# A change to a kernel

A Trainium2 kernel in Tile for eight cores. Each change is traced through the code before it is run; then its result is given, and at the end why.

## The inputs

From the reference program:

~~~python
kernel_name = 'mk_conv_seq_d2_conv_nchw256_258f44'
~~~

The reference program's inputs, by name, type and shape, before any split over the cores:

~~~text
x: bfloat16 [4, 256, 64, 64]
L0_conv_theta_w: bfloat16 [128, 256]
L0_conv_theta_b: bfloat16 [128]
L0_conv_phi_w: bfloat16 [128, 256]
L0_conv_phi_b: bfloat16 [128]
L0_conv_g_w: bfloat16 [128, 256]
L0_conv_g_b: bfloat16 [128]
L0_conv_w_w: bfloat16 [256, 128]
L0_conv_w_b: bfloat16 [256]
L0_conv_gamma: bfloat16 [256]
L0_conv_beta: bfloat16 [256]
L1_conv_theta_w: bfloat16 [32, 256]
L1_conv_theta_b: bfloat16 [32]
L1_conv_phi_w: bfloat16 [32, 256]
L1_conv_phi_b: bfloat16 [32]
L1_conv_g_w: bfloat16 [128, 256]
L1_conv_g_b: bfloat16 [128]
L1_conv_out_w: bfloat16 [256, 128]
L1_conv_out_b: bfloat16 [256]
L1_conv_gamma: bfloat16 [1]
~~~

## The kernel

This version passes the check below.

~~~python
from concourse import mybir
import concourse.bass as bass
from concourse.libnrt import logical_to_physical_core_id, PhysicalAddress, get_dma_mask_from_physical
AF = mybir.ActivationFunctionType
ALU = mybir.AluOpType
AX = mybir.AxisListType
BF = mybir.dt.bfloat16
F32 = mybir.dt.float32
NCH = 8
CW = 256
HALF = 2048.0
FULL = 4096.0
SHIFT = 45.0
def input_shard_spec():
    return {"x": (("core_a", "core_b"), None, "hbm", None)}
def _route(arm, dst_rank):
    r = arm.logical % 8
    base = arm.logical - r
    node = base + dst_rank
    dst = PhysicalAddress.from_phys(logical_to_physical_core_id(node % 128, node // 128, trn_type="TRN2"))
    mask = get_dma_mask_from_physical(arm.pa.phys, dst.phys)
    return dst, mask
def kernel(tc, ins, outs):
    nc = tc.nc
    with tc.sbuf_pool(name="sb", bufs=1) as pool, tc.psum_pool(name="ps", bufs=1) as pp:
        with tc.manual_schedule():
            _body(tc, nc, ins, outs, pool, pp)
def _body(tc, nc, ins, outs, pool, pp):
    out = outs[0]
    def T(shape, dt, name):
        return pool.tile(shape, dt, name=name)
    turn = {}
    def P(tag, shape, dt=F32):
        base, n, step = {"E": (0, 4, 1), "S": (0, 2, 2), "C": (4, 2, 1), "D": (6, 2, 1), "X": (0, 4, 1)}[tag]
        i = turn.get(tag, 0)
        turn[tag] = i + 1
        off = (base + (i % n) * step) * 2048
        return pp.tile(shape, dt, offset=off, bufs=1, name="ps_" + tag)
    def B(bank, shape, dt=F32):
        return pp.tile(shape, dt, offset=bank * 2048, bufs=1, name=f"ps_{bank}")
    V, A, G_, PE, SP = nc.vector, nc.scalar, nc.gpsimd, nc.tensor, nc.sync
    xx = T([128, 2, 2048], BF, "xx")
    xin = ins["x"][0].rearrange("(k p) a b -> p k (a b)", p=128)
    A.dma_start(out=xx[:, :, 256:512], in_=xin[:, :, 256:512])
    for lo, hi in ((0, 256), (512, 1024), (1024, 1536), (1536, 2048)):
        SP.dma_start(out=xx[:, :, lo:hi], in_=xin[:, :, lo:hi])
    wnat = T([128, 3, 256], BF, "wnat")
    for i, nm in enumerate(["phi", "g", "theta"]):
        SP.dma_start(out=wnat[:, i, :], in_=ins[f"L0_conv_{nm}_w"][:, :])
    wonat = T([128, 2, 128], BF, "wonat")
    SP.dma_start(out=wonat[:], in_=ins["L0_conv_w_w"].rearrange("(h p) i -> p h i", p=128))
    g1nat = T([128, 256], BF, "g1nat")
    SP.dma_start(out=g1nat[:], in_=ins["L1_conv_g_w"][:, :])
    ownat = T([128, 2, 128], BF, "ownat")
    SP.dma_start(out=ownat[:], in_=ins["L1_conv_out_w"].rearrange("(h p) i -> p h i", p=128))
    pid = SP.partition_id()
    A.preload_act_table_set("natural_log_exp_and_others")
    rowb = T([1, 2, 128], BF, "rowb")
    A.dma_start(out=rowb[:, 0, :], in_=ins["L0_conv_phi_b"].rearrange("(o c) -> o c", o=1))
    A.dma_start(out=rowb[:, 1, :], in_=ins["L0_conv_g_b"].rearrange("(o c) -> o c", o=1))
    ident = T([128, 128], BF, "ident")
    idf = T([128, 128], BF, "idf")
    V.memset(idf[:], 0.0)
    G_.affine_select(out=ident[:], in_=idf[:], compare_op=ALU.not_equal, fill=1.0, base=0,
                     pattern=[[-1, 128]], channel_multiplier=1)
    epsc = T([128, 1], F32, "epsc")
    V.memset(epsc[:], 1e-5)
    rowf = T([1, 2, 128], F32, "rowf")
    V.memset(rowf[:], 0.0)
    shf = T([128, 1], F32, "shf")
    V.memset(shf[:], -SHIFT)
    XT = T([128, 16, 257], BF, "XT")
    V.memset(XT[:, :, 256:257], 1.0)
    ones = T([128, 1], F32, "ones")
    V.memset(ones[:], 1.0)
    w1nat = T([96, 2, 256], BF, "w1nat")
    G_.memset(w1nat[:], 0.0)
    colb = T([128, 9], BF, "colb")
    tb1 = T([128, 1], BF, "tb1")
    G_.memset(tb1[:], 0.0)
    for i, nm in enumerate(["theta", "phi"]):
        for e in range(2):
            G_.dma_start(out=w1nat[64 * e:64 * e + 32, i, :], in_=ins[f"L1_conv_{nm}_w"][:, :])
    G_.dma_start(out=colb[:, 0:1], in_=ins["L0_conv_theta_b"].rearrange("(c o) -> c o", o=1))
    G_.dma_start(out=colb[:, 1:3], in_=ins["L0_conv_gamma"].rearrange("(h c) -> c h", h=2), allow_slow_non_contiguous=True)
    G_.dma_start(out=colb[:, 8:9], in_=ins["L1_conv_gamma"].rearrange("(o c) -> o c", o=1).broadcast_to([128, 1]))
    G_.dma_start(out=colb[:, 3:5], in_=ins["L0_conv_beta"].rearrange("(h c) -> c h", h=2), allow_slow_non_contiguous=True)
    G_.dma_start(out=colb[:, 5:6], in_=ins["L1_conv_g_b"].rearrange("(c o) -> c o", o=1))
    G_.dma_start(out=colb[:, 6:8], in_=ins["L1_conv_out_b"].rearrange("(h c) -> c h", h=2), allow_slow_non_contiguous=True)
    G_.dma_start(out=tb1[0:32, :], in_=ins["L1_conv_theta_b"].rearrange("(c o) -> c o", o=1))
    G_.dma_start(out=tb1[64:96, :], in_=ins["L1_conv_theta_b"].rearrange("(c o) -> c o", o=1))
    colf = T([128, 9], F32, "colf")
    tb1f = T([128, 1], F32, "tb1f")
    gT = T([128, 4, 132], BF, "gT")
    NM = T([128, 2, 97], BF, "NM")
    gamf = colf[:, 8:9]
    G_.tensor_scalar(rowf[:, 0, :], rowb[:, 0, :], HALF, None, ALU.mult)
    G_.memset(gT[:, :, 128:132], 1.0)
    G_.tensor_copy(colf[:], colb[:])
    G_.tensor_copy(tb1f[:], tb1[:])
    kt_rx = T([128, 128], BF, "kt_rx")
    st_rx = T([128, 8, 4], F32, "st_rx")
    phi_rx = T([96, 512], BF, "phi_rx")
    g_rx = T([128, 4, 132], BF, "g_rx")
    ok_rx = T([128, 8, 1], F32, "ok_rx")
    orx = [T([128, 8, 2, CW], BF, f"orx{k}") for k in range(NCH)]
    orx2 = [T([128, 8, 2, CW], BF, f"orx2_{k}") for k in range(NCH)]
    shared = [kt_rx, st_rx, phi_rx, g_rx, ok_rx] + orx + orx2
    with tc.collective(replica_groups=[list(range(8))], shared_outs=[s[:] for s in shared], sems=6 + 2 * NCH) as cc:
        def pair_send(dst_ap, src_ap, sem):
            for arm in tc.SwitchCoreId([mybir.EngineType.Pool], n=256):
                dst, mask = _route(arm, (arm.logical % 8) ^ 1)
                cc.remote_dma(dst_ap, src_ap, remote_sem=cc.sems[sem], pid=dst.pnc, routing_id=dst.rid,
                              dma_engine_mask=mask)
                cc.wait_inc(cc.sems[sem], bin(mask).count("1"), acquire=[dst_ap])
        def ctile(shape, dt=F32):
            return P("C", shape, dt)
        def dtile(shape, dt=F32):
            return P("D", shape, dt)
        def stile(shape, dt=F32):
            return P("S", shape, dt)
        def etile(shape, dt=F32):
            return P("E", shape, dt)
        wu = dtile([128, 128], BF)
        for _ in range(16):
            PE.transpose(wu[:], ident[:], ident[:])
        WT = T([128, 2, 384], BF, "WT")
        WoT = T([128, 256], BF, "WoT")
        outT = T([128, 256], BF, "outT")
        W1T = T([128, 2, 320], BF, "W1T")
        GG = []
        def xpose(q):
            ta = P("X", [128, 3, 256], BF)
            tb = P("X", [128, 1, 256], BF)
            for i in range(4):
                for k in range(2):
                    nt = q * 4 + i
                    dst = ta[:, i, k * 128:(k + 1) * 128] if i < 3 else tb[:, 0, k * 128:(k + 1) * 128]
                    PE.transpose(dst, xx[:, k, nt * 128:(nt + 1) * 128], ident[:])
            V.tensor_copy(XT[:, q * 4:q * 4 + 3, 0:256], ta[:])
            A.activation(out=XT[:, q * 4 + 3:q * 4 + 4, 0:256], in_=tb[:], func=AF.Copy)
        def gram(q):
            if q == 0:
                GG.append(ctile([128, 512]))
                GG.append(ctile([128, 512]))
            for i in range(4):
                nt = q * 4 + i
                PE.matmul(GG[0][:, 0:257], lhsT=XT[:, nt, 0:128], rhs=XT[:, nt, :], start=(nt == 0), stop=(nt == 15))
                PE.matmul(GG[1][:, 0:129], lhsT=XT[:, nt, 128:256], rhs=XT[:, nt, 128:257], start=(nt == 0), stop=(nt == 15))
        xpose(0)
        xpose(1)
        gram(0)
        xpose(2)
        gram(1)
        xpose(3)
        for k in range(2):
            wp = dtile([128, 3, 128], BF)
            for i in range(3):
                PE.transpose(wp[:, i, :], wnat[:, i, k * 128:(k + 1) * 128], ident[:])
            A.activation(out=WT[:, k, :], in_=wp[:].rearrange("p a b -> p (a b)"), func=AF.Copy)
        gram(2)
        wp = dtile([128, 2, 128], BF)
        for h in range(2):
            PE.transpose(wp[:, h, :], wonat[:, h, :], ident[:])
        A.activation(out=WoT[:], in_=wp[:].rearrange("p a b -> p (a b)"), func=AF.Copy)
        gram(3)
        G = T([128, 257], BF, "G")
        Gb = T([128, 257], BF, "Gb")
        G10 = T([128, 128], BF, "G10")
        A.activation(out=Gb[:, 128:257], in_=GG[1][:, 0:129], func=AF.Copy)
        V.tensor_copy(G[:], GG[0][:, 0:257])
        th0 = T([128, 2048], BF, "th0")
        thps = {}
        def theta0(q, ks=(0, 1)):
            if 0 in ks:
                thps[q] = etile([128, 512])
            tp = thps[q]
            for k in ks:
                PE.matmul(tp[:], lhsT=WT[:, k, 256:384], rhs=xx[:, k, q * 512:(q + 1) * 512], start=(k == 0), stop=(k == 1))
        def theta0_evac(q):
            A.activation(out=th0[:, q * 512:(q + 1) * 512], in_=thps[q][:], func=AF.Copy)
        scol = [G[:, 256:257], Gb[:, 256:257]]
        gblk = [[G[:, 0:128], G10[:]], [G[:, 128:256], Gb[:, 128:256]]]
        theta0(0)
        gtr = dtile([128, 128], BF)
        PE.transpose(gtr[:], G[:, 128:256], ident[:])
        A.activation(out=G10[:], in_=gtr[:], func=AF.Copy)
        theta0_evac(0)
        U = T([128, 2, 128], BF, "U")
        Uth = T([128, 2, 128], BF, "Uth")
        Up = dtile([128, 2, 128])
        def u_mm(dst, m, k, col):
            PE.matmul(dst[:, m, :], lhsT=gblk[m][k], rhs=WT[:, k, col:col + 128], start=(k == 0), stop=(k == 1))
        vps = ctile([1, 256])
        for k in range(2):
            PE.matmul(vps[:], lhsT=scol[k], rhs=WT[:, k, 0:256], start=(k == 0), stop=(k == 1))
        u_mm(Up, 1, 0, 0)
        u_mm(Up, 1, 1, 0)
        u_mm(Up, 0, 0, 0)
        u_mm(Up, 0, 1, 0)
        v2 = T([1, 256], BF, "v2")
        V.tensor_tensor(v2[:], vps[:], rowf[:].rearrange("p a b -> p (a b)"), ALU.add)
        A.activation(out=U[:], in_=Up[:], func=AF.Copy)
        theta0(1)
        theta0_evac(1)
        ktp = ctile([128, 128])
        for k in range(2):
            PE.matmul(ktp[:], lhsT=WT[:, k, 128:256], rhs=U[:, k, :], start=(k == 0), stop=False)
        PE.matmul(ktp[:], lhsT=rowb[:, 1, :], rhs=v2[:, 0:128], start=False, stop=False)
        PE.matmul(ktp[:], lhsT=v2[:, 128:256], rhs=rowb[:, 0, :], start=False, stop=True)
        KT = T([128, 128], BF, "KT")
        V.tensor_scalar(KT[:], ktp[:], 1.0 / FULL, None, ALU.mult)
        pair_send(kt_rx[:], KT[:], 0)
        vtp = ctile([1, 128])
        for k in range(2):
            PE.matmul(vtp[:], lhsT=scol[k], rhs=WT[:, k, 256:384], start=(k == 0), stop=(k == 1))
        Ut = dtile([128, 2, 128])
        for m in range(2):
            for k in range(2):
                u_mm(Ut, m, k, 256)
        A.activation(out=Uth[:], in_=Ut[:], func=AF.Copy)
        vtn = T([1, 128], BF, "vtn")
        vth = T([1, 128], BF, "vth")
        V.tensor_scalar(vtn[:], vtp[:], -1.0 / HALF, None, ALU.mult)
        V.tensor_copy(vth[:], vtp[:])
        mps = ctile([128, 1])
        for k in range(2):
            PE.matmul(mps[:], lhsT=WT[:, k, 256:384], rhs=scol[k], start=(k == 0), stop=(k == 1))
        muc = T([128, 1], BF, "muc")
        V.scalar_tensor_tensor(muc[:], mps[:], 1.0 / HALF, colf[:, 0:1], ALU.mult, ALU.add)
        Pps = dtile([128, 256])
        PE.matmul(Pps[:], lhsT=KT[:], rhs=WoT[:], start=True, stop=False)
        theta0(2)
        theta0_evac(2)
        theta0(3)
        theta0_evac(3)
        ttp = ctile([128, 128])
        for k in range(2):
            PE.matmul(ttp[:], lhsT=WT[:, k, 256:384], rhs=Uth[:, k, :], start=(k == 0), stop=False)
        PE.matmul(ttp[:], lhsT=vth[:], rhs=vtn[:], start=False, stop=True)
        Tc = T([128, 128], BF, "Tc")
        V.tensor_scalar(Tc[:], ttp[:], 1.0 / (8.0 * HALF), None, ALU.mult)
        def w1(k):
            wp = ctile([128, 320], BF)
            for i in range(2):
                PE.transpose(wp[:, i * 224:i * 224 + 96], w1nat[:, i, k * 128:(k + 1) * 128], ident[0:96, 0:96])
            PE.transpose(wp[:, 96:224], g1nat[:, k * 128:(k + 1) * 128], ident[:])
            V.tensor_copy(W1T[:, k, :], wp[:])
        w1(0)
        w1(1)
        phps = []
        gps = {}
        def phi_first(q):
            phps.append(etile([128, 512]))
            for k in range(2):
                PE.matmul(phps[q][0:96, :], lhsT=W1T[:, k, 224:320], rhs=xx[:, k, q * 512:(q + 1) * 512], start=(k == 0), stop=False)
        def g_first(q, bank):
            gps[q] = B(bank, [128, 512])
            for k in range(2):
                PE.matmul(gps[q][:], lhsT=W1T[:, k, 96:224], rhs=xx[:, k, q * 512:(q + 1) * 512], start=(k == 0), stop=False)
        phi_first(0)
        PE.matmul(Pps[:], lhsT=kt_rx[:], rhs=WoT[:], start=False, stop=True)
        Pb = T([128, 256], BF, "Pb")
        V.tensor_copy(Pb[:], Pps[:])
        PTps = dtile([128, 2, 128])
        for h in range(2):
            PE.matmul(PTps[:, h, :], lhsT=WoT[:, h * 128:(h + 1) * 128], rhs=KT[:], start=True, stop=False)
            PE.matmul(PTps[:, h, :], lhsT=WoT[:, h * 128:(h + 1) * 128], rhs=kt_rx[:], start=False, stop=True)
        PT = T([128, 2, 128], BF, "PT")
        A.activation(out=PT[:], in_=PTps[:], func=AF.Copy)
        phi_first(1)
        mub = ctile([128, 4])
        for h in range(2):
            PE.matmul(mub[:, h:h + 1], lhsT=Pb[:, h * 128:(h + 1) * 128], rhs=muc[:], start=True, stop=True)
            PE.matmul(mub[:, 2 + h:3 + h], lhsT=Pb[:, h * 128:(h + 1) * 128], rhs=colb[:, 0:1], start=True, stop=True)
        tpp = dtile([128, 2, 128])
        for h in range(2):
            PE.matmul(tpp[:, h, :], lhsT=Pb[:, h * 128:(h + 1) * 128], rhs=Tc[:], start=True, stop=True)
        phi_first(2)
        stat = T([128, 4], F32, "stat")
        mub_s = T([128, 2], F32, "mub_s")
        ptbs = T([128, 2], F32, "ptbs")
        A.activation(out=mub_s[:], in_=mub[:, 0:2], func=AF.Square, scale=0.3535533905932738)
        A.activation(out=stat[:, 2:4], in_=mub[:, 0:2], func=AF.Copy, scale=0.125)
        A.activation(out=ptbs[:], in_=mub[:, 2:4], func=AF.Copy)
        scr = T([128, 128], BF, "scr")
        qc = T([128, 2], F32, "qc")
        for h in range(2):
            V.scalar_tensor_tensor(scr[:], tpp[:, h, :], 1.0, PT[:, h, :], ALU.mult, ALU.mult, accum_out=qc[:, h:h + 1])
        V.tensor_tensor(stat[:, 0:2], qc[:], mub_s[:], ALU.add)
        inc = cc.remote_dma_broadcast_einops(st_rx[:], stat[:], remote_sem=cc.sems[1], repeat="R p f -> S p R f")
        cc.wait_inc(cc.sems[1], inc, acquire=[st_rx[:]])
        wp = B(7, [128, 2, 128], BF)
        for h in range(2):
            PE.transpose(wp[:, h, :], ownat[:, h, :], ident[:])
        phi_first(3)
        g_first(0, 4)
        g_first(1, 5)
        g_first(2, 6)
        bs = T([128, 4], F32, "bs")
        V.tensor_reduce(bs[:], st_rx[:].rearrange("p r f -> p f r"), axis=AX.X, op=ALU.add)
        nms = T([128, 2], F32, "nms")
        V.scalar_tensor_tensor(nms[:], bs[:, 2:4], -1.0, bs[:, 2:4], ALU.mult, ALU.mult)
        var = T([128, 2], F32, "var")
        for h in range(2):
            V.tensor_scalar(var[:, h:h + 1], bs[:, h:h + 1], nms[:, h:h + 1], 0.0, ALU.add, ALU.max)
        lnv = T([128, 2], F32, "lnv")
        rstd = T([128, 2], F32, "rstd")
        A.activation(out=lnv[:], in_=var[:], func=AF.Ln, bias=epsc[:])
        A.activation(out=rstd[:], in_=lnv[:], func=AF.Exp, scale=-0.5)
        A.activation(out=outT[:], in_=wp[:].rearrange("p a b -> p (a b)"), func=AF.Copy, scale=gamf)
        PTs = T([128, 2, 128], BF, "PTs")
        for h in range(2):
            V.tensor_scalar(PTs[:, h, :], PT[:, h, :], rstd[:, h:h + 1], colf[:, 1 + h:2 + h], ALU.mult, ALU.mult)
        dco = T([128, 2], F32, "dco")
        scl = T([128, 2], F32, "scl")
        dcb = T([128, 2], BF, "dcb")
        G_.tensor_tensor(scl[:], rstd[:], colf[:, 1:3], ALU.mult)
        G_.tensor_tensor(dco[:], ptbs[:], bs[:, 2:4], ALU.subtract)
        G_.tensor_tensor(dco[:], dco[:], scl[:], ALU.mult)
        G_.tensor_tensor(dco[:], dco[:], colf[:, 3:5], ALU.add)
        G_.tensor_copy(dcb[:], dco[:])
        Qp = B(7, [128, 320])
        Qa = T([128, 320], BF, "Qa")
        for h in range(2):
            PE.matmul(Qp[:, 224:320], lhsT=PTs[:, h, :], rhs=W1T[:, h, 224:320], start=(h == 0), stop=(h == 1))
        for h in range(2):
            PE.matmul(Qp[:, 0:224], lhsT=PTs[:, h, :], rhs=W1T[:, h, 0:224], start=(h == 0), stop=(h == 1))
        V.tensor_copy(Qa[:, 224:320], Qp[:, 224:320])
        V.tensor_copy(Qa[:, 0:224], Qp[:, 0:224])
        phi = T([96, 512], BF, "phi")
        pev = [T([128, 512], BF, f"pev{i}") for i in range(5)]
        pev4 = pev[4]
        pmx = [T([128, 256], BF, f"pmx{i}") for i in range(5)]
        def pool_psum(dst, src):
            V.tensor_reduce(dst.rearrange("p (y x) -> p y x", y=4),
                            src.rearrange("p (y dy x dx) -> p y x dy dx", y=4, dy=2, dx=2), axis=AX.XY, op=ALU.max)
        def phi_second(q):
            PE.matmul(phps[q][0:96, :], lhsT=Qa[:, 224:320], rhs=th0[:, q * 512:(q + 1) * 512], start=False, stop=True)
        csum = T([96, 1], F32, "csum")
        negc = T([96, 1], F32, "negc")
        pho = T([97, 512], BF, "pho")
        phr = T([97, 512], BF, "phr")
        def pool_a(i, np_):
            v = pev[i][0:np_].rearrange("p (y dy r) -> p y dy r", y=4, dy=2)
            V.tensor_tensor(pmx[i][0:np_].rearrange("p (y r) -> p y r", y=4), v[:, :, 0, :], v[:, :, 1, :], ALU.max)
        def pool_b(dst, i, np_):
            w = pmx[i][0:np_].rearrange("p (r dx) -> p r dx", dx=2)
            V.tensor_tensor(dst, w[:, :, 0], w[:, :, 1], ALU.max)
        def pool_p(i, src, np_):
            v = src.rearrange("p (y dy r) -> p y dy r", y=4, dy=2)
            G_.tensor_tensor(pmx[i][0:np_].rearrange("p (y r) -> p y r", y=4), v[:, :, 0, :], v[:, :, 1, :], ALU.max)
        def g_second(q):
            PE.matmul(gps[q][:], lhsT=Qa[:, 96:224], rhs=th0[:, q * 512:(q + 1) * 512], start=False, stop=True)
        for q in range(4):
            phi_second(q)
        A.activation(out=pev[0][0:96, :], in_=phps[1][0:96, :], func=AF.Copy)
        pool_psum(phi[:, 0:128], phps[0][0:96, :])
        A.activation(out=pev[1][0:96, :], in_=phps[2][0:96, :], func=AF.Copy)
        V.tensor_reduce(csum[:], phi[:, 0:128], axis=AX.X, op=ALU.add)
        pool_a(0, 96)
        V.tensor_scalar(negc[:], csum[:], -1.0 / 128.0, None, ALU.mult)
        pool_b(phi[:, 128:256], 0, 96)
        pool_a(1, 96)
        pool_b(phi[:, 256:384], 1, 96)
        pool_psum(phi[:, 384:512], phps[3][0:96, :])
        pair_send(phi_rx[:], phi[:], 2)
        V.tensor_scalar(pho[0:96, :], phi[:], negc[:], None, ALU.add)
        gpl = T([128, 512], BF, "gpl")
        tha = T([97, 2048], BF, "tha")
        def theta_mm(dst, lo, hi):
            for k in range(2):
                PE.matmul(dst, lhsT=W1T[:, k, 0:96], rhs=xx[:, k, lo:hi], start=(k == 0), stop=False)
            PE.matmul(dst, lhsT=Qa[:, 0:96], rhs=th0[:, lo:hi], start=False, stop=True)
        def theta(lo, hi, eng):
            tp = ctile([128, 512])
            src, dst = tp[0:96, 0:hi - lo], tha[0:96, lo:hi]
            theta_mm(src, lo, hi)
            if eng is V:
                V.tensor_scalar(dst, src, thb[:], None, ALU.add)
            else:
                A.activation(out=dst, in_=src, func=AF.Identity, bias=thb[:])
        g_second(0)
        cps = B(7, [128, 2 + CW])
        for k in range(2):
            PE.matmul(cps[0:96, 0:1], lhsT=W1T[:, k, 0:96], rhs=dcb[:, k:k + 1], start=(k == 0), stop=(k == 1))
        for k in range(2):
            PE.matmul(cps[:, 1:2], lhsT=W1T[:, k, 96:224], rhs=dcb[:, k:k + 1], start=(k == 0), stop=(k == 1))
        theta_mm(cps[0:96, 2:2 + CW], 0, CW)
        g_second(1)
        g_second(2)
        gps[3] = B(3, [128, 512])
        for k in range(2):
            PE.matmul(gps[3][:], lhsT=W1T[:, k, 96:224], rhs=xx[:, k, 1536:2048], start=(k == 0), stop=False)
        g_second(3)
        thb = T([96, 1], F32, "thb")
        gbc = T([128, 1], BF, "gbc")
        A.activation(out=pev[2][:], in_=gps[0][:], func=AF.Copy)
        A.activation(out=thb[:], in_=cps[0:96, 0:1], func=AF.Identity, bias=tb1f[0:96, :])
        A.activation(out=tha[0:96, 0:CW], in_=cps[0:96, 2:2 + CW], func=AF.Identity, bias=thb[:])
        A.activation(out=pev[3][:], in_=gps[2][:], func=AF.Copy)
        A.activation(out=pev4[:], in_=gps[3][:], func=AF.Copy)
        A.activation(out=gbc[:], in_=cps[:, 1:2], func=AF.Identity, bias=colf[:, 5:6])
        pool_a(2, 128)
        pool_b(gpl[:, 0:128], 2, 128)
        pool_psum(gpl[:, 128:256], gps[1][:])
        pool_a(3, 128)
        pool_b(gpl[:, 256:384], 3, 128)
        V.tensor_scalar(phr[0:96, :], phi_rx[:], negc[:], None, ALU.add)
        pool_a(4, 128)
        pool_b(gpl[:, 384:512], 4, 128)
        Psc = T([128, 256], BF, "Psc")
        fpss = T([128, 2], F32, "fpss")
        fin = T([128, 2], F32, "fin")
        def final_bias():
            for h in range(2):
                PE.matmul(fps[:, h:h + 1], lhsT=outT[:, h * 128:(h + 1) * 128], rhs=gbc[:], start=True, stop=True)
            V.tensor_copy(fpss[:], fps[:])
            G_.tensor_scalar(fin[:], colf[:, 6:8], gamf, None, ALU.mult)
            G_.tensor_tensor(fin[:], fin[:], fpss[:], ALU.add)
            G_.tensor_tensor(fin[:], fin[:], dco[:], ALU.add)
        mx = T([128, 4], F32, "mx")
        rl = T([128, NCH, 2], F32, "rl")
        PTl = [T([128, 2, 4, CW], BF, f"PTl{i}") for i in range(2)]
        att = [T([128, 2, 128], BF, f"att{i}") for i in range(2)]
        attT = [T([128, CW], BF, f"attT{i}") for i in range(2)]
        ot = [T([128, 2, CW], BF, f"ot{i}") for i in range(NCH)]
        keys = [pho, phr]
        vals = [gT, g_rx]
        def logits(c, hf, rows=32):
            s = stile([128, 2, 2, CW])
            for u in range(2):
                for e in range(2):
                    rg = 64 * e
                    jt = 2 * u + e
                    PE.matmul(s[:, e, u, :], lhsT=keys[hf][rg:rg + rows, jt * 128:(jt + 1) * 128],
                              rhs=tha[rg:rg + rows, c * CW:(c + 1) * CW], start=True, stop=True)
            return s
        def expo(c, hf, s, bias):
            kw = {"bias": bias} if bias is not None else {}
            A.activation(out=PTl[c % 2][:, hf], in_=s[:].rearrange("p e u i -> p (e u) i"), func=AF.Exp, **kw)
        apss = {}
        def pv(c):
            for t in range(2):
                ap_ = apss[c, t] = ctile([128, 132])
                n = 0
                for hf in range(2):
                    for sl in range(4):
                        jt = 2 * (sl % 2) + sl // 2
                        PE.matmul(ap_[:, 0:129], lhsT=PTl[c % 2][:, hf, sl, t * 128:(t + 1) * 128],
                                  rhs=vals[hf][:, jt, 0:129], start=(n == 0), stop=(n == 7))
                        n += 1
                V.reciprocal(rl[:, c, t:t + 1], ap_[:, 128:129])
                V.tensor_scalar(att[c % 2][:, t, :], ap_[:, 0:128], rl[:, c, t:t + 1], None, ALU.mult)
        ops = {}
        def out_first(c):
            ops[c] = dtile([128, 2, CW])
        def tpose(c):
            tp = dtile([128, 2, 128], BF)
            for t in range(2):
                PE.transpose(tp[:, t, :], att[c % 2][:, t, :], ident[:])
            V.tensor_copy(attT[c % 2][:], tp[:].rearrange("p t c -> p (t c)"))
        def out_mm(c, h, last):
            if not last:
                PE.matmul(ops[c][:, h, :], lhsT=Psc[:, h * 128:(h + 1) * 128], rhs=th0[:, c * CW:(c + 1) * CW], start=True, stop=False)
            else:
                PE.matmul(ops[c][:, h, :], lhsT=outT[:, h * 128:(h + 1) * 128], rhs=attT[c % 2][:], start=False, stop=True)
        def out_evac(c):
            for h in range(2):
                V.scalar_tensor_tensor(ot[c][:, h, :], ops[c][:, h, :], fin[:, h:h + 1], xx[:, h, c * CW:(c + 1) * CW], ALU.add, ALU.add)
        def send(c, slow=False):
            for arm in tc.SwitchCoreId([mybir.EngineType.Pool], n=256):
                r = arm.logical % 8
                if r == 0:
                    if not slow:
                        cc.wait_inc(cc.sems[4 + c], 3 * 16, acquire=[orx[c][:, 1:4]])
                        cc.wait_inc(cc.sems[4 + NCH + c], 4 * 8, acquire=[orx[c][:, 4:8]])
                    continue
                dst, mask = _route(arm, 0)
                sem = 5 + 2 * NCH if slow else 4 + c + (0 if r < 4 else NCH)
                cc.remote_dma((orx2 if slow else orx)[c][:, r, :, :], ot[c][:], remote_sem=cc.sems[sem], pid=dst.pnc,
                              routing_id=dst.rid, dma_engine_mask=mask)
        def stores(rx):
            ov = out.rearrange("b (h p) y x -> p b h (y x)", p=128)
            with tc.If(pid == 0):
                for c in range(NCH):
                    for r in range(8):
                        b, hf = r // 2, r % 2
                        src = ot[c][:] if r == 0 else rx[c][:, r, :, :]
                        SP.dma_start(out=ov[:, b, :, hf * 2048 + c * CW:hf * 2048 + (c + 1) * CW], in_=src)
        s0 = logits(0, 0)
        expo(0, 0, s0, shf[:])
        theta(CW, 512, V)
        gtp = dtile([128, 4, 128], BF)
        for q in range(4):
            PE.transpose(gtp[:, q, :], gpl[:, q * 128:(q + 1) * 128], ident[:])
        V.tensor_copy(gT[:, :, 0:128], gtp[:])
        pair_send(g_rx[:], gT[:], 3)
        s1 = logits(0, 1)
        expo(0, 1, s1, shf[:])
        pst = dtile([128, 256], BF)
        for h in range(2):
            PE.transpose(pst[:, h * 128:(h + 1) * 128], PTs[:, h, :], ident[:])
        V.tensor_copy(Psc[:], pst[:])
        theta(512, 1024, V)
        fps = dtile([128, 2])
        final_bias()
        theta(1024, 1536, V)
        theta(1536, 2048, V)
        s0 = logits(1, 0)
        s1 = logits(1, 1)
        for c in range(1, NCH + 1):
            pv(c - 1)
            if c < NCH:
                expo(c, 0, s0, shf[:])
            if c + 1 < NCH:
                s0 = logits(c + 1, 0)
            out_first(c - 1)
            for h in range(1):
                out_mm(c - 1, h, False)
            tpose(c - 1)
            if c < NCH:
                expo(c, 1, s1, shf[:])
            if c + 1 < NCH:
                s1 = logits(c + 1, 1)
            out_mm(c - 1, 0, True)
            out_mm(c - 1, 1, False)
            out_mm(c - 1, 1, True)
            out_evac(c - 1)
            send(c - 1)
        stores(orx)
        okt = T([128, 2 * NCH], F32, "okt")
        okc = T([128, 1], F32, "okc")
        rlv = rl[:].rearrange("p c t -> p (c t)")
        V.tensor_scalar(okt[:], rlv, 1e-30, None, ALU.is_gt)
        V.scalar_tensor_tensor(okt[:], rlv, 1e28, okt[:], ALU.is_lt, ALU.mult, accum_out=okc[:])
        inc = cc.remote_dma_broadcast_einops(ok_rx[:], okc[:], remote_sem=cc.sems[4 + 2 * NCH], repeat="R p f -> S p R f")
        cc.wait_inc(cc.sems[4 + 2 * NCH], inc, acquire=[ok_rx[:]])
        okp = ctile([1, 8])
        PE.matmul(okp[:], lhsT=ones[:], rhs=ok_rx[:].rearrange("p r f -> p (r f)"), start=True, stop=True)
        oks = T([1, 1], F32, "oks")
        V.tensor_reduce(oks[:], okp[:], axis=AX.X, op=ALU.add)
        bad = T([1, 1], mybir.dt.int32, "bad")
        V.tensor_scalar(bad[:], oks[:], 8.0 * 128 * 2 * NCH - 0.5, None, ALU.is_lt)
        redo = nc.values_load(bad[0:1, 0:1], min_val=0, max_val=1)
        with tc.If(redo):
            G_.memset(NM[:], 0.0)
            for t in (pho, phr):
                G_.memset(t[32:33, :], 1.0)
                G_.memset(t[96:97, :], 1.0)
            for c in range(NCH):
                for t in range(2):
                    s = stile([128, 2, 512])
                    for hf in range(2):
                        PE.matmul(s[:, hf, :], lhsT=tha[0:32, c * CW + t * 128:c * CW + (t + 1) * 128], rhs=keys[hf][0:32, :], start=True, stop=True)
                    V.tensor_reduce(mx[:, t:t + 1], s[:].rearrange("p f j -> p (f j)"), axis=AX.X, op=ALU.max)
                for e in range(2):
                    V.tensor_scalar(NM[:, :, 32 + 64 * e:33 + 64 * e], mx[:, 0:2].unsqueeze(2), -1.0, None, ALU.mult)
                np_ = dtile([128, 2, 128], BF)
                for t in range(2):
                    PE.transpose(np_[0:97, t, :], NM[:, t, :], ident[:])
                npv = np_[:].rearrange("p t c -> p (t c)")
                for rr in (32, 96):
                    V.tensor_copy(tha[rr:rr + 1, c * CW:(c + 1) * CW], npv[rr:rr + 1, :])
                for hf in range(2):
                    expo(c, hf, logits(c, hf, 33), None)
                pv(c)
                tpose(c)
                out_first(c)
                for h in range(2):
                    out_mm(c, h, False)
                    out_mm(c, h, True)
                out_evac(c)
                send(c, slow=True)
            for arm in tc.SwitchCoreId([mybir.EngineType.Pool], n=256):
                if arm.logical % 8 == 0:
                    cc.wait_inc(cc.sems[5 + 2 * NCH], NCH * (3 * 16 + 4 * 8), acquire=[o[:, 1:8] for o in orx2])
            stores(orx2)
~~~

## The check

Each version is built for the chip and then run in the instruction-level simulator with its race detector on. The run must end, and the outputs must be finite and agree with the reference within bounds. A version can fail by a data race, a semaphore race, a deadlock, NaN or inf, wrong values, a read of memory that it has not written, or a refusal by the build. The simulator fills memory that was never written with NaN and refuses most reads of bytes that still belong to an earlier tile. Tile gives a tile its slot at its first write; tiles of one tag take their slots in the order in which the code first writes them, while other ready work may be reordered; a deadlock over slots is found when the kernel is built. The race detector takes semaphore waits and drains, with what follows from them, as order. Queue order serves between TensorE's matmuls and transposes, except in the row-tile case below; on another engine it does not order a compute instruction's write after an earlier compute instruction's read, whatever the distance. It also counts as data races, when nothing orders them, two engines on one PSUM bank and 32-partition quadrant, reads included; two matmuls from different row tiles of one tiling mode into one bank and quadrant; and two Pool instructions in which different Q7 cores both read or both write the same 16 partitions, the cores being counted from each operand's start partition. A wait on an engine's compute instruction covers its earlier compute instructions. Most reads of SBUF or PSUM bytes last written under another tensor's name are refused, padding included.

## Change 1, to the kernel above

~~~diff
--- before.py
+++ after.py
@@ -179,13 +179,31 @@
                 PE.matmul(tp[:], lhsT=WT[:, k, 256:384], rhs=xx[:, k, q * 512:(q + 1) * 512], start=(k == 0), stop=(k == 1))
         def theta0_evac(q):
             A.activation(out=th0[:, q * 512:(q + 1) * 512], in_=thps[q][:], func=AF.Copy)
+        def w1(k):
+            wp = P("X", [128, 320], BF)
+            for i in range(2):
+                PE.transpose(wp[:, i * 224:i * 224 + 96], w1nat[:, i, k * 128:(k + 1) * 128], ident[0:96, 0:96])
+            PE.transpose(wp[:, 96:224], g1nat[:, k * 128:(k + 1) * 128], ident[:])
+            V.tensor_copy(W1T[:, k, :], wp[:])
+        phps = []
+        gps = {}
+        def phi_first(q):
+            phps.append(etile([128, 512]))
+            for k in range(2):
+                PE.matmul(phps[q][0:96, :], lhsT=W1T[:, k, 224:320], rhs=xx[:, k, q * 512:(q + 1) * 512], start=(k == 0), stop=False)
+        def g_first(q, bank):
+            gps[q] = B(bank, [128, 512])
+            for k in range(2):
+                PE.matmul(gps[q][:], lhsT=W1T[:, k, 96:224], rhs=xx[:, k, q * 512:(q + 1) * 512], start=(k == 0), stop=False)
+        def g_second(q):
+            PE.matmul(gps[q][:], lhsT=Qtg[:, 96:224], rhs=th0[:, q * 512:(q + 1) * 512], start=False, stop=True)
         scol = [G[:, 256:257], Gb[:, 256:257]]
         gblk = [[G[:, 0:128], G10[:]], [G[:, 128:256], Gb[:, 128:256]]]
-        theta0(0)
+        w1(0)
+        w1(1)
         gtr = dtile([128, 128], BF)
         PE.transpose(gtr[:], G[:, 128:256], ident[:])
         A.activation(out=G10[:], in_=gtr[:], func=AF.Copy)
-        theta0_evac(0)
         U = T([128, 2, 128], BF, "U")
         Uth = T([128, 2, 128], BF, "Uth")
         Up = dtile([128, 2, 128])
@@ -201,8 +219,8 @@
         v2 = T([1, 256], BF, "v2")
         V.tensor_tensor(v2[:], vps[:], rowf[:].rearrange("p a b -> p (a b)"), ALU.add)
         A.activation(out=U[:], in_=Up[:], func=AF.Copy)
-        theta0(1)
-        theta0_evac(1)
+        theta0(0)
+        theta0_evac(0)
         ktp = ctile([128, 128])
         for k in range(2):
             PE.matmul(ktp[:], lhsT=WT[:, k, 128:256], rhs=U[:, k, :], start=(k == 0), stop=False)
@@ -230,35 +248,15 @@
         V.scalar_tensor_tensor(muc[:], mps[:], 1.0 / HALF, colf[:, 0:1], ALU.mult, ALU.add)
         Pps = dtile([128, 256])
         PE.matmul(Pps[:], lhsT=KT[:], rhs=WoT[:], start=True, stop=False)
-        theta0(2)
-        theta0_evac(2)
-        theta0(3)
-        theta0_evac(3)
+        theta0(1)
+        theta0_evac(1)
         ttp = ctile([128, 128])
         for k in range(2):
             PE.matmul(ttp[:], lhsT=WT[:, k, 256:384], rhs=Uth[:, k, :], start=(k == 0), stop=False)
         PE.matmul(ttp[:], lhsT=vth[:], rhs=vtn[:], start=False, stop=True)
+        theta0(2, (0,))
         Tc = T([128, 128], BF, "Tc")
         V.tensor_scalar(Tc[:], ttp[:], 1.0 / (8.0 * HALF), None, ALU.mult)
-        def w1(k):
-            wp = ctile([128, 320], BF)
-            for i in range(2):
-                PE.transpose(wp[:, i * 224:i * 224 + 96], w1nat[:, i, k * 128:(k + 1) * 128], ident[0:96, 0:96])
-            PE.transpose(wp[:, 96:224], g1nat[:, k * 128:(k + 1) * 128], ident[:])
-            V.tensor_copy(W1T[:, k, :], wp[:])
-        w1(0)
-        w1(1)
-        phps = []
-        gps = {}
-        def phi_first(q):
-            phps.append(etile([128, 512]))
-            for k in range(2):
-                PE.matmul(phps[q][0:96, :], lhsT=W1T[:, k, 224:320], rhs=xx[:, k, q * 512:(q + 1) * 512], start=(k == 0), stop=False)
-        def g_first(q, bank):
-            gps[q] = B(bank, [128, 512])
-            for k in range(2):
-                PE.matmul(gps[q][:], lhsT=W1T[:, k, 96:224], rhs=xx[:, k, q * 512:(q + 1) * 512], start=(k == 0), stop=False)
-        phi_first(0)
         PE.matmul(Pps[:], lhsT=kt_rx[:], rhs=WoT[:], start=False, stop=True)
         Pb = T([128, 256], BF, "Pb")
         V.tensor_copy(Pb[:], Pps[:])
@@ -268,7 +266,7 @@
             PE.matmul(PTps[:, h, :], lhsT=WoT[:, h * 128:(h + 1) * 128], rhs=kt_rx[:], start=False, stop=True)
         PT = T([128, 2, 128], BF, "PT")
         A.activation(out=PT[:], in_=PTps[:], func=AF.Copy)
-        phi_first(1)
+        theta0(2, (1,))
         mub = ctile([128, 4])
         for h in range(2):
             PE.matmul(mub[:, h:h + 1], lhsT=Pb[:, h * 128:(h + 1) * 128], rhs=muc[:], start=True, stop=True)
@@ -276,7 +274,7 @@
         tpp = dtile([128, 2, 128])
         for h in range(2):
             PE.matmul(tpp[:, h, :], lhsT=Pb[:, h * 128:(h + 1) * 128], rhs=Tc[:], start=True, stop=True)
-        phi_first(2)
+        theta0(3)
         stat = T([128, 4], F32, "stat")
         mub_s = T([128, 2], F32, "mub_s")
         ptbs = T([128, 2], F32, "ptbs")
@@ -290,13 +288,16 @@
         V.tensor_tensor(stat[:, 0:2], qc[:], mub_s[:], ALU.add)
         inc = cc.remote_dma_broadcast_einops(st_rx[:], stat[:], remote_sem=cc.sems[1], repeat="R p f -> S p R f")
         cc.wait_inc(cc.sems[1], inc, acquire=[st_rx[:]])
-        wp = B(7, [128, 2, 128], BF)
+        theta0_evac(2)
+        theta0_evac(3)
+        wp = dtile([128, 2, 128], BF)
         for h in range(2):
             PE.transpose(wp[:, h, :], ownat[:, h, :], ident[:])
-        phi_first(3)
+        A.activation(out=outT[:], in_=wp[:].rearrange("p a b -> p (a b)"), func=AF.Copy, scale=gamf)
+        for q in range(4):
+            phi_first(q)
         g_first(0, 4)
         g_first(1, 5)
-        g_first(2, 6)
         bs = T([128, 4], F32, "bs")
         V.tensor_reduce(bs[:], st_rx[:].rearrange("p r f -> p f r"), axis=AX.X, op=ALU.add)
         nms = T([128, 2], F32, "nms")
@@ -308,7 +309,6 @@
         rstd = T([128, 2], F32, "rstd")
         A.activation(out=lnv[:], in_=var[:], func=AF.Ln, bias=epsc[:])
         A.activation(out=rstd[:], in_=lnv[:], func=AF.Exp, scale=-0.5)
-        A.activation(out=outT[:], in_=wp[:].rearrange("p a b -> p (a b)"), func=AF.Copy, scale=gamf)
         PTs = T([128, 2, 128], BF, "PTs")
         for h in range(2):
             V.tensor_scalar(PTs[:, h, :], PT[:, h, :], rstd[:, h:h + 1], colf[:, 1 + h:2 + h], ALU.mult, ALU.mult)
@@ -320,58 +320,42 @@
         G_.tensor_tensor(dco[:], dco[:], scl[:], ALU.mult)
         G_.tensor_tensor(dco[:], dco[:], colf[:, 3:5], ALU.add)
         G_.tensor_copy(dcb[:], dco[:])
-        Qp = B(7, [128, 320])
-        Qa = T([128, 320], BF, "Qa")
-        for h in range(2):
-            PE.matmul(Qp[:, 224:320], lhsT=PTs[:, h, :], rhs=W1T[:, h, 224:320], start=(h == 0), stop=(h == 1))
-        for h in range(2):
-            PE.matmul(Qp[:, 0:224], lhsT=PTs[:, h, :], rhs=W1T[:, h, 0:224], start=(h == 0), stop=(h == 1))
-        V.tensor_copy(Qa[:, 224:320], Qp[:, 224:320])
-        V.tensor_copy(Qa[:, 0:224], Qp[:, 0:224])
+        Qp1 = B(7, [128, 96])
+        Qp2 = B(6, [128, 224])
+        Qphi = T([128, 96], BF, "Qphi")
+        Qtg = T([128, 224], BF, "Qtg")
+        for h in range(2):
+            PE.matmul(Qp1[:], lhsT=PTs[:, h, :], rhs=W1T[:, h, 224:320], start=(h == 0), stop=(h == 1))
+        for h in range(2):
+            PE.matmul(Qp2[:], lhsT=PTs[:, h, :], rhs=W1T[:, h, 0:224], start=(h == 0), stop=(h == 1))
+        V.tensor_copy(Qphi[:], Qp1[:])
+        A.activation(out=Qtg[:], in_=Qp2[:], func=AF.Copy)
         phi = T([96, 512], BF, "phi")
-        pev = [T([128, 512], BF, f"pev{i}") for i in range(5)]
-        pev4 = pev[4]
-        pmx = [T([128, 256], BF, f"pmx{i}") for i in range(5)]
+        pev = [T([128, 512], BF, f"pev{i}") for i in range(6)]
+        pmx = [T([128, 256], BF, f"pmx{i}") for i in range(6)]
         def pool_psum(dst, src):
             V.tensor_reduce(dst.rearrange("p (y x) -> p y x", y=4),
                             src.rearrange("p (y dy x dx) -> p y x dy dx", y=4, dy=2, dx=2), axis=AX.XY, op=ALU.max)
         def phi_second(q):
-            PE.matmul(phps[q][0:96, :], lhsT=Qa[:, 224:320], rhs=th0[:, q * 512:(q + 1) * 512], start=False, stop=True)
+            PE.matmul(phps[q][0:96, :], lhsT=Qphi[:], rhs=th0[:, q * 512:(q + 1) * 512], start=False, stop=True)
         csum = T([96, 1], F32, "csum")
         negc = T([96, 1], F32, "negc")
         pho = T([97, 512], BF, "pho")
         phr = T([97, 512], BF, "phr")
         def pool_a(i, np_):
-            v = pev[i][0:np_].rearrange("p (y dy r) -> p y dy r", y=4, dy=2)
-            V.tensor_tensor(pmx[i][0:np_].rearrange("p (y r) -> p y r", y=4), v[:, :, 0, :], v[:, :, 1, :], ALU.max)
+            V.tensor_tensor(pmx[i][0:np_], pev[i][0:np_, 0:256], pev[i][0:np_, 256:512], ALU.max)
         def pool_b(dst, i, np_):
-            w = pmx[i][0:np_].rearrange("p (r dx) -> p r dx", dx=2)
-            V.tensor_tensor(dst, w[:, :, 0], w[:, :, 1], ALU.max)
-        def pool_p(i, src, np_):
-            v = src.rearrange("p (y dy r) -> p y dy r", y=4, dy=2)
-            G_.tensor_tensor(pmx[i][0:np_].rearrange("p (y r) -> p y r", y=4), v[:, :, 0, :], v[:, :, 1, :], ALU.max)
-        def g_second(q):
-            PE.matmul(gps[q][:], lhsT=Qa[:, 96:224], rhs=th0[:, q * 512:(q + 1) * 512], start=False, stop=True)
-        for q in range(4):
-            phi_second(q)
-        A.activation(out=pev[0][0:96, :], in_=phps[1][0:96, :], func=AF.Copy)
-        pool_psum(phi[:, 0:128], phps[0][0:96, :])
-        A.activation(out=pev[1][0:96, :], in_=phps[2][0:96, :], func=AF.Copy)
-        V.tensor_reduce(csum[:], phi[:, 0:128], axis=AX.X, op=ALU.add)
-        pool_a(0, 96)
-        V.tensor_scalar(negc[:], csum[:], -1.0 / 128.0, None, ALU.mult)
-        pool_b(phi[:, 128:256], 0, 96)
-        pool_a(1, 96)
-        pool_b(phi[:, 256:384], 1, 96)
-        pool_psum(phi[:, 384:512], phps[3][0:96, :])
-        pair_send(phi_rx[:], phi[:], 2)
-        V.tensor_scalar(pho[0:96, :], phi[:], negc[:], None, ALU.add)
+            w = pmx[i][0:np_].rearrange("p (y dy r) -> p y dy r", y=4, dy=2)
+            V.tensor_tensor(dst.rearrange("p (y r) -> p y r", y=4), w[:, :, 0, :], w[:, :, 1, :], ALU.max)
+        def evac_dx(i, src, np_):
+            A.activation(out=pev[i][0:np_].rearrange("p (dx r) -> p dx r", dx=2),
+                         in_=src.rearrange("p (r dx) -> p dx r", dx=2), func=AF.Copy)
         gpl = T([128, 512], BF, "gpl")
         tha = T([97, 2048], BF, "tha")
         def theta_mm(dst, lo, hi):
             for k in range(2):
                 PE.matmul(dst, lhsT=W1T[:, k, 0:96], rhs=xx[:, k, lo:hi], start=(k == 0), stop=False)
-            PE.matmul(dst, lhsT=Qa[:, 0:96], rhs=th0[:, lo:hi], start=False, stop=True)
+            PE.matmul(dst, lhsT=Qtg[:, 0:96], rhs=th0[:, lo:hi], start=False, stop=True)
         def theta(lo, hi, eng):
             tp = ctile([128, 512])
             src, dst = tp[0:96, 0:hi - lo], tha[0:96, lo:hi]
@@ -380,35 +364,48 @@
                 V.tensor_scalar(dst, src, thb[:], None, ALU.add)
             else:
                 A.activation(out=dst, in_=src, func=AF.Identity, bias=thb[:])
-        g_second(0)
+        thb = T([96, 1], F32, "thb")
+        gbc = T([128, 1], BF, "gbc")
+        for q in range(4):
+            phi_second(q)
         cps = B(7, [128, 2 + CW])
         for k in range(2):
             PE.matmul(cps[0:96, 0:1], lhsT=W1T[:, k, 0:96], rhs=dcb[:, k:k + 1], start=(k == 0), stop=(k == 1))
         for k in range(2):
             PE.matmul(cps[:, 1:2], lhsT=W1T[:, k, 96:224], rhs=dcb[:, k:k + 1], start=(k == 0), stop=(k == 1))
         theta_mm(cps[0:96, 2:2 + CW], 0, CW)
+        g_second(0)
         g_second(1)
-        g_second(2)
-        gps[3] = B(3, [128, 512])
-        for k in range(2):
-            PE.matmul(gps[3][:], lhsT=W1T[:, k, 96:224], rhs=xx[:, k, 1536:2048], start=(k == 0), stop=False)
-        g_second(3)
-        thb = T([96, 1], F32, "thb")
-        gbc = T([128, 1], BF, "gbc")
-        A.activation(out=pev[2][:], in_=gps[0][:], func=AF.Copy)
+        for q, bank in ((2, 6), (3, 3)):
+            g_first(q, bank)
+            g_second(q)
+        for q in (1, 2, 3):
+            evac_dx(q - 1, phps[q][0:96, :], 96)
         A.activation(out=thb[:], in_=cps[0:96, 0:1], func=AF.Identity, bias=tb1f[0:96, :])
         A.activation(out=tha[0:96, 0:CW], in_=cps[0:96, 2:2 + CW], func=AF.Identity, bias=thb[:])
-        A.activation(out=pev[3][:], in_=gps[2][:], func=AF.Copy)
-        A.activation(out=pev4[:], in_=gps[3][:], func=AF.Copy)
+        evac_dx(3, gps[0][:], 128)
         A.activation(out=gbc[:], in_=cps[:, 1:2], func=AF.Identity, bias=colf[:, 5:6])
-        pool_a(2, 128)
-        pool_b(gpl[:, 0:128], 2, 128)
-        pool_psum(gpl[:, 128:256], gps[1][:])
+        evac_dx(4, gps[1][:], 128)
+        evac_dx(5, gps[2][:], 128)
+        pool_psum(phi[:, 0:128], phps[0][0:96, :])
+        pool_a(0, 96)
+        V.tensor_reduce(csum[:], phi[:, 0:32], axis=AX.X, op=ALU.add)
+        pool_b(phi[:, 128:256], 0, 96)
+        V.tensor_scalar(negc[:], csum[:], -1.0 / 32.0, None, ALU.mult)
+        pool_a(1, 96)
+        pool_b(phi[:, 256:384], 1, 96)
+        pool_a(2, 96)
+        pool_b(phi[:, 384:512], 2, 96)
+        pair_send(phi_rx[:], phi[:], 2)
+        V.tensor_scalar(pho[0:96, :], phi[:], negc[:], None, ALU.add)
         pool_a(3, 128)
-        pool_b(gpl[:, 256:384], 3, 128)
+        pool_a(4, 128)
+        pool_b(gpl[:, 0:128], 3, 128)
+        pool_b(gpl[:, 128:256], 4, 128)
+        pool_a(5, 128)
+        pool_psum(gpl[:, 384:512], gps[3][:])
+        pool_b(gpl[:, 256:384], 5, 128)
         V.tensor_scalar(phr[0:96, :], phi_rx[:], negc[:], None, ALU.add)
-        pool_a(4, 128)
-        pool_b(gpl[:, 384:512], 4, 128)
         Psc = T([128, 256], BF, "Psc")
         fpss = T([128, 2], F32, "fpss")
         fin = T([128, 2], F32, "fin")
@@ -492,7 +489,7 @@
         expo(0, 0, s0, shf[:])
         theta(CW, 512, V)
         gtp = dtile([128, 4, 128], BF)
-        for q in range(4):
+        for q in (0, 1, 2, 3):
             PE.transpose(gtp[:, q, :], gpl[:, q * 128:(q + 1) * 128], ident[:])
         V.tensor_copy(gT[:, :, 0:128], gtp[:])
         pair_send(g_rx[:], gT[:], 3)
@@ -501,16 +498,16 @@
         pst = dtile([128, 256], BF)
         for h in range(2):
             PE.transpose(pst[:, h * 128:(h + 1) * 128], PTs[:, h, :], ident[:])
-        V.tensor_copy(Psc[:], pst[:])
+        A.activation(out=Psc[:], in_=pst[:], func=AF.Copy)
         theta(512, 1024, V)
         fps = dtile([128, 2])
         final_bias()
-        theta(1024, 1536, V)
-        theta(1536, 2048, V)
         s0 = logits(1, 0)
         s1 = logits(1, 1)
         for c in range(1, NCH + 1):
             pv(c - 1)
+            if c in (1, 2):
+                theta(512 + 512 * c, 1024 + 512 * c, V)
             if c < NCH:
                 expo(c, 0, s0, shf[:])
             if c + 1 < NCH:
~~~

### Trace

**Step 1. Hunks in order.**
- `w1`, `phi_first`, `g_first`, `g_second` are defined earlier. `w1` takes tag X, not C. `g_second` reads the new `Qtg`.
- `w1(0)`, `w1(1)` take the place of `theta0(0)`; `theta0(0..3)` each run later. `theta0(2)` is split by `ks`. Bank tag E.
- The old C-tag `w1` and the interleaved `phi_first` calls go.
- `wp` for `ownat` is `dtile`, not `B(7)`. `outT`, `theta0_evac(2)` and `theta0_evac(3)` move. `g_first(2)` is deferred.
- `Qp`/`Qa` become `Qp1` (bank 7), `Qp2` (bank 6), `Qphi`, `Qtg`.
- `pev`, `pmx` grow to six. `evac_dx` is new, `pool_a`/`pool_b` are rewritten, `csum` reads 32 columns.
- `gps[2]` (bank 6) and `gps[3]` (bank 3) are written before the `evac_dx` lines.
- `Psc` is copied by ScalarE. The last two `theta` calls enter the loop at `c in (1, 2)`.

**Step 2. X and E banks.** Four `xpose` calls use X turns 0 to 7, banks 0,1,2,3,0,1,2,3. `w1(0)` gets turn 8, bank 0; `w1(1)` gets bank 1. Their former holders are `xpose(2)`'s `ta` and `tb`, read by the two `XT` copies long before. E then gives `theta0(0..3)` banks 0 to 3 and `phi_first(0..3)` banks 0 to 3. `theta0(0)` follows `V.tensor_copy(W1T[:, k, :], wp[:])`, and each `phi_first(q)` follows `theta0_evac(q)`. No overlap arises there.

**Step 3. Split accumulation.** Does anything clear bank 2 between `theta0(2, (0,))` and `theta0(2, (1,))`? Between them lie `Pps` (bank 7) and `PTps` (bank 6). The Trainium skill states that a first matmul clears bits only over its own bank and written quadrants, so bank 2 keeps its partial sum. `thps[2]` is created with `0 in ks` and reused.

**Step 4. C and D turns.** C: GG 4,5; `vps` 4; `ktp` 5; `vtp` 4; `mps` 5; `ttp` 4; `mub` 5. Dropping two C tiles keeps parity. `g_first(0, 4)` follows `Tc`, and `g_first(1, 5)` follows the three `mub` reads. D: `wu` 6, two `wp` 7,6, `wonat` 7, `gtr` 6, `Up` 7, `Ut` 6, `Pps` 7, `PTps` 6, `tpp` 7, new `wp` 6, `gtp` 7, `pst` 6, `fps` 7, `ops[0]` 6, `tpose(0)` 7. New `wp` follows the `PT` copy; `Qp2` in bank 6 follows the `outT` read; `Qp1` in bank 7 follows the `qc` reads of `tpp`. `gtp` in 7 follows the `cps` reads, and `pst` in 6 follows `evac_dx(5, gps[2][:], 128)`.

**Step 5. Bank 3.** `g_first(3, 3)` opens bank 3 while `phps[3]` has its only read, `evac_dx(2, phps[3][0:96, :], 96)`, later in the text. Does this deadlock or overwrite? `gps[3]` gets its slot at first write, which must wait for `phps[3]` to be released after all its accessors. TensorE stalls at `g_first(3, 3)`. ScalarE's queue before that read holds `outT`, `lnv`, `rstd`, `Qtg`, `evac_dx(0)` and `evac_dx(1)`. These need `Qp2` and `phi_second(1..2)`; `evac_dx(2)` needs `phi_second(3)`, issued by `for q in range(4): phi_second(q)` ahead of the stall. No member waits for `gps[3]`, so the wait graph has no cycle. A scheduler that placed instructions strictly in text order across all engines would stick here; `manual_schedule`'s body is not printed. Slot waits with other engines proceeding resolve it.

**Step 6. Bank 6 and bank 7 successors.** `g_first(2, 6)` follows `A.activation(out=Qtg[:], in_=Qp2[:]...)`. `cps` in 7 follows `V.tensor_copy(Qphi[:], Qp1[:])`. Inside `cps` each group ends before the next starts, so clearing bits in the bank harms no open sum. `theta_mm` and `g_second` read `Qtg` columns 0:96 and 96:224, matching `W1T[:, h, 0:224]`.

**Step 7. Pooling layout.** Column index is (y, dy, x, dx) = 4·2·32·2 = 512. `evac_dx` writes dx=0 to 0:256 and dx=1 to 256:512, with r = (y, dy, x). `pool_a` takes the maximum of the halves. `pool_b` splits 256 as 4·2·32 and folds dy into 128. That equals `pool_psum`'s result. A strided fp32 PSUM read by ScalarE is legal; only speed suffers. Indices: phi 1,2,3 use `pev[0..2]`, g 0,1,2 use `pev[3..5]`; `phps[0]` and `gps[3]` go through `pool_psum`. All 512 columns of `phi` and `gpl` are written.

**Step 8. Is `negc` wrong?** It is now a mean over 32 keys. Adding one vector to every key of both `pho` and `phr` moves each query's logits by one constant, which the softmax ratio cancels. Range could shift under `shf`, but the `okt` test and the `redo` branch cover row sums that stay finite but come out too small or too large. Values stay equal apart from rounding.

**Step 9. The loop.** `logits(1, *)` needs `tha` 256:512, from `theta(CW, 512, V)`. Trip c=1 writes 1024:1536 and asks `logits(2)` (512:768, ready). c=2 writes 1536:2048 and asks `logits(3)`. c=3 asks `logits(4)` at 1024, written at c=1; c=6 asks 1792:2048, written at c=2. C banks: theta 4,5; `pv(0)` 4,5; theta 4; `pv(1)` 5,4; theta 5; `pv(2)` 4,5. Each is read directly after its writes.

**Step 10. Cross-engine cycles and names.** ScalarE's `Psc` copy follows `expo(0, 1)`, which needs `phr`; VectorE reaches `phr` with only ScalarE evacuations and the partner's `phi` send before it. Sends keep order 0,1,2,3. `pev4`, `pool_p` and `Qa` have no remaining use. The closures over `Qtg` and `thb` run after their assignment.

**Step 11. SBUF bytes per partition.** `orx`+`orx2` 131072; `xx` 8192; `XT` 8224; `th0`+`tha` 8192; `ot` 8192; `PTl` 8192; `att`+`attT` 2048: 174112. Weights, identity and row tiles, `W1T` and `WT` through `outT`: 184096. `G` to `scr`, with `kt_rx` and `PTs`: 190048. Keys and values with `gpl`, `Psc`, `NM`, `Q*` and statistics receivers: 199008. `pev` 6144, `pmx` 3072: 208224. Small tiles about 1120: near 209344. The Trainium skill gives about 208 KiB usable, so it fits by about 3.5 KB.

**Step 12. Forecast.** No failure followed. The riskiest access is `gps[3]` taking bank 3 ahead of its predecessor's textual read; `evac_dx(q - 1, phps[q][0:96, :], 96)` depends only on earlier TensorE work and so releases it. A build-time slot deadlock is the residual danger, and a pass is expected.

Verdict before the run: it passes the check (chance of passing: 77 in 100).

### Result

The version passed the check.

## Why change 1 passed

A near version deadlocked:

~~~text
concourse.bass_interp.DeadlockException: Deadlock detected!
Tile ps_D_1597 (needed by I-1598, InstMatmult from kernel.py::492) is waiting for a slot of tag 'offset=14336 bytes=2048 bufs=1 align_bytes=32' of pool 'ps' (bufs=1); all of that tag's slots are held by ps_7_1010.
If the tiles on a line above must be live at the same time, raise bufs= for their tag or give some of them another tag.
If tiles on the same bytes must be live at the same time, give one of them other bytes, for example with offset= or a larger ring window.
Core 0, ins I-1599, InstMatmult from kernel.py::492 deadlocked waiting for instruction I-1598, InstMatmult from kernel.py::492 to start in instruction I-1599
[cut]
~~~

From that version to this one:

~~~diff
--- before.py
+++ after.py
@@ -385,4 +385,5 @@
         A.activation(out=tha[0:96, 0:CW], in_=cps[0:96, 2:2 + CW], func=AF.Identity, bias=thb[:])
         evac_dx(3, gps[0][:], 128)
+        A.activation(out=gbc[:], in_=cps[:, 1:2], func=AF.Identity, bias=colf[:, 5:6])
         evac_dx(4, gps[1][:], 128)
         evac_dx(5, gps[2][:], 128)
@@ -495,5 +496,4 @@
         s1 = logits(0, 1)
         expo(0, 1, s1, shf[:])
-        A.activation(out=gbc[:], in_=cps[:, 1:2], func=AF.Identity, bias=colf[:, 5:6])
         pst = dtile([128, 256], BF)
         for h in range(2):
~~~

The weak place is bank 7 between `cps` and `gtp`. The change turns `ownat`'s `wp` from `B(7, ...)` into a `dtile`, so the D turns shift by one: `wp` takes bank 6 and `gtp` bank 7 (offset 7·2048 = 14336), which `cps` still holds. In the kernel before the change, `gtp` fell on bank 6 and only `pst` on 7.

A tile takes its slot at its first write, so the `gtp` transposes wait until every reader of `cps` is done. The last is `A.activation(out=gbc[:], in_=cps[:, 1:2], ...)`. Here it stands after `evac_dx(3, ...)`, and nothing ahead of it on ScalarE needs TensorE work issued after `gtp`.

The near version put that line after `expo(0, 1, s1, shf[:])`. Under `tc.manual_schedule()` ScalarE issues its instructions in the written order, so `gbc` waited for that `expo`. The `expo` needs `logits(0, 1)`, which TensorE issues after the `gtp` transposes. Those waited for `cps`: a cycle.

The message agrees: `ps_D_1597` waits for `offset=14336`, held by `ps_7_1010`. By the line counts of the diffs, line 492 of the near version is the `gtp` transpose, and `cps` is the last `B(7, ...)` tile before it. The deciding rule is Tile's slot rule, shown by the message, with `tc.manual_schedule()`, in which ScalarE issues its instructions in the written order.

On a chip. No chip run of this version is shown, and a pass in the simulator leaves that open.

The trace in hindsight. Step 4 decided it: its D count puts `gtp` in bank 7, and "`gtp` in 7 follows the `cps` reads" is true. It does not name `gbc`, nor test the ScalarE queue ahead of that read, and step 12 ranked bank 3 as riskiest instead. Step 10's "only" is too narrow: before `phr`, VectorE also reads TensorE results directly in the `pool_psum` calls on `phps[0]` and `gps[3]`. Both need only TensorE work issued before `gtp`, so no cycle follows from them. The counts recompute: D turn 11 is bank 7, and the SBUF sum is 208224 + 1120 = 209344, about 3,500 below the usable space of about 208 KiB. Step 5 rested on the unprinted body of `manual_schedule`; the pass settles that doubt, as `gps[3]` obtained bank 3 although `phps[3]` is read later in the text. It also settles step 12's residual slot deadlock.

To carry over. When a change adds or removes one tile of a rotating PSUM tag, recount the banks of the later tiles. For each new predecessor, check that each reader's in-order queue holds, ahead of that read, nothing needing TensorE work issued after the waiting write.
